# Semaphore ordering of the rotary-embedding and head-norm stage of the self-attention block on the vector engine, with reused scratch slots

A Trainium2 kernel in raw Bass, reviewed for correctness before it was run.

## The reference

~~~python
import numpy as np
import jax
import jax.numpy as jnp
def _softmax(x, axis=-1):
    return jax.nn.softmax(x, axis=axis)
def _gelu(x):
    return jax.nn.gelu(x, approximate=True)
def _silu(x):
    return jax.nn.silu(x)
def _sigmoid(x):
    return jax.nn.sigmoid(x)
def _layernorm(x, axis=-1, eps=1e-05):
    m = jnp.mean(x, axis=axis, keepdims=True)
    v = jnp.var(x, axis=axis, keepdims=True)
    return (x - m) / jnp.sqrt(v + eps)
def _scatter_add(tgt, idx, src, axis=0):
    return tgt.at[idx].add(src)
def _segment_sum(src, seg, n):
    return jax.ops.segment_sum(src, seg, n)
kernel_name = 'mk_perceiver_d1_seqx_r2_6ea839'
def setup_inputs(seed: int=0):
    np.random.seed(seed)
    _w = jnp.asarray
    def _rec_inputs():
        import jax
        import jax.numpy as jnp
        _rk = jax.random.key(seed)
        x = -9.806e-05 + 1 * jax.random.normal(jax.random.fold_in(_rk, 1), (1, 512, 512), jnp.float32)
        _lenS = 512 - jax.random.randint(jax.random.fold_in(_rk, 7), (1,), 0, max(1, 512 // 4) + 1, jnp.int32)
        _lenS2 = 8192 - jax.random.randint(jax.random.fold_in(_rk, 8), (1,), 0, max(1, 8192 // 4) + 1, jnp.int32)
        _ctx_1024P = jax.random.normal(jax.random.fold_in(_rk, 11), (1, 16, 512), jnp.float32)
        _ctx_1024c = jax.random.dirichlet(jax.random.fold_in(_rk, 511), 0.3 * jnp.ones((16,), jnp.float32), (1, 8192))
        _ctx_1024t = jnp.einsum('bsk,bkd->bsd', _ctx_1024c, _ctx_1024P)
        _ctx_1024t = _ctx_1024t * jax.lax.rsqrt(jnp.mean(jnp.square(_ctx_1024t)) + 1e-12) * 0.953939
        ctx_1024 = -1.52775e-05 + 0.999936 * (_ctx_1024t + 0.3 * jax.random.normal(jax.random.fold_in(_rk, 611), (1, 8192, 512), jnp.float32))
        return (x, ctx_1024)
    x, ctx_1024 = _rec_inputs()
    def _L0_xattn_setup():
        import jax, jax.numpy as jnp
        import numpy as np
        EPS = 1e-06
        NUM_ITERS = 3
        def rmsnorm(x, w, eps=EPS):
            return x * jax.lax.rsqrt(jnp.mean(x * x, axis=-1, keepdims=True) + eps) * w
        def gru_cell(x, h, wi, wh, bi, bh):
            d = h.shape[-1]
            gi = jnp.einsum('...d,ed->...e', x, wi) + bi
            gh = jnp.einsum('...d,ed->...e', h, wh) + bh
            ir, iz, inn = (gi[..., :d], gi[..., d:2 * d], gi[..., 2 * d:])
            hr, hz, hn = (gh[..., :d], gh[..., d:2 * d], gh[..., 2 * d:])
            r = jax.nn.sigmoid(ir + hr)
            z = jax.nn.sigmoid(iz + hz)
            n = jnp.tanh(inn + r * hn)
            return (1.0 - z) * n + z * h
        key = jax.random.key(seed)
        ks = jax.random.split(key, 12)
        B, K, M, d = (8, 64, 2048, 512)
        s = 0.02
        return {'slots': jax.random.normal(ks[0], (B, K, d), jnp.float32), 'P': jax.random.normal(ks[1], (B, M, d), jnp.float32), 'Wq': jax.random.normal(ks[2], (d, d), jnp.float32) * s, 'Wk': jax.random.normal(ks[3], (d, d), jnp.float32) * s, 'Wv': jax.random.normal(ks[4], (d, d), jnp.float32) * s, 'gru_wi': jax.random.normal(ks[5], (3 * d, d), jnp.float32) * s, 'gru_wh': jax.random.normal(ks[6], (3 * d, d), jnp.float32) * s, 'gru_bi': jax.random.normal(ks[7], (3 * d,), jnp.float32) * s, 'gru_bh': jax.random.normal(ks[8], (3 * d,), jnp.float32) * s, 'slot_norm_w': jnp.ones((d,), jnp.float32), 'input_norm_w': jnp.ones((d,), jnp.float32)}
    _L0_xattn_all = _L0_xattn_setup()
    _L0_xattn_in = {k: v for k, v in _L0_xattn_all.items() if k in ('Wq', 'Wk', 'Wv', 'gru_wi', 'gru_wh', 'gru_bi', 'gru_bh', 'slot_norm_w', 'input_norm_w')}
    del _L0_xattn_all
    def _L0_attn_setup():
        import jax, jax.numpy as jnp
        import numpy as np
        EPS = 1e-06
        ROPE_BASE = 10000.0
        def _rope(t):
            B, T, H, D = t.shape
            half = D // 2
            inv_freq = 1.0 / ROPE_BASE ** (jnp.arange(0, half, dtype=jnp.float32) * 2.0 / D)
            ang = jnp.arange(T, dtype=jnp.float32)[:, None] * inv_freq[None, :]
            cos = jnp.cos(ang)[None, :, None, :]
            sin = jnp.sin(ang)[None, :, None, :]
            x1, x2 = (t[..., :half], t[..., half:])
            return jnp.concatenate([x1 * cos - x2 * sin, x2 * cos + x1 * sin], axis=-1)
        def _rmsnorm(t, w):
            ms = jnp.mean(t * t, axis=-1, keepdims=True)
            return t * jax.lax.rsqrt(ms + EPS) * w
        key = jax.random.key(seed)
        k1, k2, k3 = jax.random.split(key, 3)
        B, T, C, H = (2, 1024, 512, 16)
        D = C // H
        s = 1.0 / np.sqrt(C)
        return {'x': jax.random.normal(k1, (B, T, C), dtype=jnp.float32), 'w_qkv': jax.random.normal(k2, (3 * C, C), dtype=jnp.float32) * s, 'w_out': jax.random.normal(k3, (C, C), dtype=jnp.float32) * s, 'q_norm_w': jnp.ones((D,), dtype=jnp.float32), 'k_norm_w': jnp.ones((D,), dtype=jnp.float32)}
    _L0_attn_all = _L0_attn_setup()
    _L0_attn_in = {k: v for k, v in _L0_attn_all.items() if k in ('w_qkv', 'w_out', 'q_norm_w', 'k_norm_w')}
    del _L0_attn_all
    def _L0_ffn_setup():
        import jax, jax.numpy as jnp
        import numpy as np
        B, T, D_MODEL = (4, 1024, 512)
        N_EXPERTS, TOP_K, D_EXPERT = (6, 2, 256)
        QUANT_TEMP = 0.3
        _ANCHOR_IDS = [63, 6, 0, 18, 45, 27]
        def _q6_idx_to_vertex(idx):
            bits = [idx >> 5 - b & 1 for b in range(6)]
            return [2.0 * b - 1.0 for b in bits]
        def _anchors():
            return jnp.asarray(np.array([_q6_idx_to_vertex(i) for i in _ANCHOR_IDS], dtype=np.float32))
        def _router(x, proj_w, anchors, routing_temp):
            z = jnp.einsum('btd,ed->bte', x, proj_w)
            q = jnp.tanh(z / QUANT_TEMP)
            dot = jnp.einsum('btd,ed->bte', q, anchors)
            hamming = (6.0 - dot) * 0.5
            logits = -hamming / jnp.clip(routing_temp, 0.1)
            topk_logits, topk_idx = jax.lax.top_k(logits, TOP_K)
            topk_w = jax.nn.softmax(topk_logits, axis=-1)
            onehot = jax.nn.one_hot(topk_idx, N_EXPERTS, dtype=x.dtype)
            expert_weights = jnp.einsum('btke,btk->bte', onehot, topk_w)
            return (expert_weights, q)
        key = jax.random.key(seed)
        k_x, k_p, k_w1, k_w2 = jax.random.split(key, 4)
        x = jax.random.normal(k_x, (B, T, D_MODEL), dtype=jnp.float32)
        proj_w = jax.random.normal(k_p, (6, D_MODEL), dtype=jnp.float32) * 0.02
        anchors = _anchors()
        routing_temp = jnp.array(1.0, dtype=jnp.float32)
        s1 = 1.0 / np.sqrt(D_MODEL)
        s2 = 1.0 / np.sqrt(D_EXPERT)
        w1 = jax.random.uniform(k_w1, (N_EXPERTS, D_MODEL, D_EXPERT), jnp.float32, -s1, s1)
        w2 = jax.random.uniform(k_w2, (N_EXPERTS, D_EXPERT, D_MODEL), jnp.float32, -s2, s2)
        return {'x': x, 'proj_w': proj_w, 'anchors': anchors, 'routing_temp': routing_temp, 'w1': w1, 'w2': w2}
    _L0_ffn_all = _L0_ffn_setup()
    _L0_ffn_in = {k: v for k, v in _L0_ffn_all.items() if k in ('proj_w', 'anchors', 'routing_temp', 'w1', 'w2')}
    del _L0_ffn_all
    return {'x': x, 'ctx_1024': ctx_1024, 'L0_xattn_Wq': _L0_xattn_in['Wq'], 'L0_xattn_Wk': _L0_xattn_in['Wk'], 'L0_xattn_Wv': _L0_xattn_in['Wv'], 'L0_xattn_gru_wi': _L0_xattn_in['gru_wi'], 'L0_xattn_gru_wh': _L0_xattn_in['gru_wh'], 'L0_xattn_gru_bi': _L0_xattn_in['gru_bi'], 'L0_xattn_gru_bh': _L0_xattn_in['gru_bh'], 'L0_xattn_slot_norm_w': _L0_xattn_in['slot_norm_w'], 'L0_xattn_input_norm_w': _L0_xattn_in['input_norm_w'], 'L0_attn_w_qkv': _L0_attn_in['w_qkv'], 'L0_attn_w_out': _L0_attn_in['w_out'], 'L0_attn_q_norm_w': _L0_attn_in['q_norm_w'], 'L0_attn_k_norm_w': _L0_attn_in['k_norm_w'], 'L0_ffn_proj_w': _L0_ffn_in['proj_w'], 'L0_ffn_anchors': _L0_ffn_in['anchors'], 'L0_ffn_routing_temp': _L0_ffn_in['routing_temp'], 'L0_ffn_w1': _L0_ffn_in['w1'], 'L0_ffn_w2': _L0_ffn_in['w2']}
def reference(x, ctx_1024, L0_xattn_Wq, L0_xattn_Wk, L0_xattn_Wv, L0_xattn_gru_wi, L0_xattn_gru_wh, L0_xattn_gru_bi, L0_xattn_gru_bh, L0_xattn_slot_norm_w, L0_xattn_input_norm_w, L0_attn_w_qkv, L0_attn_w_out, L0_attn_q_norm_w, L0_attn_k_norm_w, L0_ffn_proj_w, L0_ffn_anchors, L0_ffn_routing_temp, L0_ffn_w1, L0_ffn_w2):
    import jax
    import jax.numpy as jnp
    def _L0_xattn_ref(slots, P, Wq, Wk, Wv, gru_wi, gru_wh, gru_bi, gru_bh, slot_norm_w, input_norm_w):
        import jax, jax.numpy as jnp
        import numpy as np
        EPS = 1e-06
        NUM_ITERS = 3
        def rmsnorm(x, w, eps=EPS):
            return x * jax.lax.rsqrt(jnp.mean(x * x, axis=-1, keepdims=True) + eps) * w
        def gru_cell(x, h, wi, wh, bi, bh):
            d = h.shape[-1]
            gi = jnp.einsum('...d,ed->...e', x, wi) + bi
            gh = jnp.einsum('...d,ed->...e', h, wh) + bh
            ir, iz, inn = (gi[..., :d], gi[..., d:2 * d], gi[..., 2 * d:])
            hr, hz, hn = (gh[..., :d], gh[..., d:2 * d], gh[..., 2 * d:])
            r = jax.nn.sigmoid(ir + hr)
            z = jax.nn.sigmoid(iz + hz)
            n = jnp.tanh(inn + r * hn)
            return (1.0 - z) * n + z * h
        d = slots.shape[-1]
        scale = d ** (-0.5)
        Pn = rmsnorm(P, input_norm_w)
        k_proj = jnp.einsum('bmd,ed->bme', Pn, Wk)
        v_proj = jnp.einsum('bmd,ed->bme', Pn, Wv)
        for _ in range(NUM_ITERS):
            sn = rmsnorm(slots, slot_norm_w)
            q = jnp.einsum('bkd,ed->bke', sn, Wq)
            scores = jnp.einsum('bkd,bmd->bkm', q, k_proj) * scale
            attn = jax.nn.softmax(scores, axis=-2)
            attn = attn / (jnp.sum(attn, axis=-1, keepdims=True) + EPS)
            updates = jnp.einsum('bkm,bmd->bkd', attn, v_proj)
            slots = gru_cell(updates, slots, gru_wi, gru_wh, gru_bi, gru_bh)
        return slots
    def _L0_attn_ref(x, w_qkv, w_out, q_norm_w, k_norm_w):
        import jax, jax.numpy as jnp
        import numpy as np
        EPS = 1e-06
        ROPE_BASE = 10000.0
        def _rope(t):
            B, T, H, D = t.shape
            half = D // 2
            inv_freq = 1.0 / ROPE_BASE ** (jnp.arange(0, half, dtype=jnp.float32) * 2.0 / D)
            ang = jnp.arange(T, dtype=jnp.float32)[:, None] * inv_freq[None, :]
            cos = jnp.cos(ang)[None, :, None, :]
            sin = jnp.sin(ang)[None, :, None, :]
            x1, x2 = (t[..., :half], t[..., half:])
            return jnp.concatenate([x1 * cos - x2 * sin, x2 * cos + x1 * sin], axis=-1)
        def _rmsnorm(t, w):
            ms = jnp.mean(t * t, axis=-1, keepdims=True)
            return t * jax.lax.rsqrt(ms + EPS) * w
        B, T, C = x.shape
        H = 16
        D = C // H
        qkv = x @ w_qkv.T
        q, k, v = jnp.split(qkv, 3, axis=-1)
        q = q.reshape(B, T, H, D)
        k = k.reshape(B, T, H, D)
        v = v.reshape(B, T, H, D)
        q = _rmsnorm(_rope(q), q_norm_w)
        k = _rmsnorm(_rope(k), k_norm_w)
        scale = 1.0 / np.sqrt(D)
        attn = jnp.einsum('bqhd,bkhd->bhqk', q, k) * scale
        causal = jnp.tril(jnp.ones((T, T), dtype=bool))
        attn = jnp.where(causal[None, None], attn, -jnp.inf)
        attn = jax.nn.softmax(attn, axis=-1)
        out = jnp.einsum('bhqk,bkhd->bqhd', attn, v).reshape(B, T, C)
        return out @ w_out.T
    def _L0_ffn_ref(x, proj_w, anchors, routing_temp, w1, w2):
        import jax, jax.numpy as jnp
        import numpy as np
        B, T, D_MODEL = (4, 1024, 512)
        N_EXPERTS, TOP_K, D_EXPERT = (6, 2, 256)
        QUANT_TEMP = 0.3
        _ANCHOR_IDS = [63, 6, 0, 18, 45, 27]
        def _q6_idx_to_vertex(idx):
            bits = [idx >> 5 - b & 1 for b in range(6)]
            return [2.0 * b - 1.0 for b in bits]
        def _anchors():
            return jnp.asarray(np.array([_q6_idx_to_vertex(i) for i in _ANCHOR_IDS], dtype=np.float32))
        def _router(x, proj_w, anchors, routing_temp):
            z = jnp.einsum('btd,ed->bte', x, proj_w)
            q = jnp.tanh(z / QUANT_TEMP)
            dot = jnp.einsum('btd,ed->bte', q, anchors)
            hamming = (6.0 - dot) * 0.5
            logits = -hamming / jnp.clip(routing_temp, 0.1)
            topk_logits, topk_idx = jax.lax.top_k(logits, TOP_K)
            topk_w = jax.nn.softmax(topk_logits, axis=-1)
            onehot = jax.nn.one_hot(topk_idx, N_EXPERTS, dtype=x.dtype)
            expert_weights = jnp.einsum('btke,btk->bte', onehot, topk_w)
            return (expert_weights, q)
        expert_weights, q = _router(x, proj_w, anchors, routing_temp)
        h = jax.nn.gelu(jnp.einsum('btd,edh->bteh', x, w1))
        out = jnp.einsum('bteh,ehd,bte->btd', h, w2, expert_weights)
        return out
    x = x + _L0_xattn_ref(_layernorm(x, axis=-1), ctx_1024, L0_xattn_Wq, L0_xattn_Wk, L0_xattn_Wv, L0_xattn_gru_wi, L0_xattn_gru_wh, L0_xattn_gru_bi, L0_xattn_gru_bh, L0_xattn_slot_norm_w, L0_xattn_input_norm_w)
    x = x + _L0_attn_ref(_layernorm(x, axis=-1), L0_attn_w_qkv, L0_attn_w_out, L0_attn_q_norm_w, L0_attn_k_norm_w)
    x = x + _L0_ffn_ref(_layernorm(x, axis=-1), L0_ffn_proj_w, L0_ffn_anchors, L0_ffn_routing_temp, L0_ffn_w1, L0_ffn_w2)
    return x
_drawn_inputs = setup_inputs
def setup_inputs(seed=0):
    import zlib
    import numpy as np
    out = dict(_drawn_inputs(seed))
    spreads = {'L0_xattn_slot_norm_w': (1.0, 0.6),
     'L0_xattn_input_norm_w': (1.0, 0.6),
     'L0_attn_q_norm_w': (1.0, 0.6),
     'L0_attn_k_norm_w': (1.0, 0.6)}
    factors = {'L0_xattn_Wq': 6.695, 'L0_xattn_Wk': 7.821, 'L0_xattn_gru_bh': 4.411}
    for name, (base, spread) in spreads.items():
        noise = np.random.default_rng([zlib.crc32(name.encode()), seed]).standard_normal(out[name].shape)
        drawn = base * np.exp(spread * noise) if base else spread * noise
        out[name] = jnp.asarray(drawn.astype(out[name].dtype))
    for name, factor in factors.items():
        out[name] = (out[name] * factor).astype(out[name].dtype)
    return out
~~~

## The kernel before

This version failed with a data race:

~~~text
RaceCondition: Single-core race (core 0)
WRITE(wr) without proper synchronization with prior op READ(wr) which is DVE instruction #1362, but this WRITE is only synchronized with DVE instructions through #1361.
Prior Instruction I-2360 : DVE TensorTensor wait:S[rope_step]>=3 out=[dt.float32@wr_set:[[3584, 128], [1, 512]]] in=[dt.float32@wr_set:[[3584, 128], [1, 512]], dt.float32@wr_set+1024:[[3584, 128], [1, 512]]] op=AluOpType.add  update:S[qk_rot]++1
Current Instruction I-2363 : DVE TensorTensor out=[dt.float32@wr_set+1024:[[3584, 128], [32, 16], [1, 16]]] in=[dt.float32@bank1_set+16:[[512, 128], [32, 16], [1, 16]], dt.float32@sm_set+235:[[491, 128], [0, 16], [1, 16]]] op=AluOpType.mult  update:S[rope_step]++1
~~~

Parts that the change does not touch are left out, as marked.

~~~python
from contextlib import ExitStack
import numpy as np
import concourse.bass as bass
from concourse import mybir
F32 = mybir.dt.float32
F16 = mybir.dt.float16
BF16 = mybir.dt.bfloat16
ALU = mybir.AluOpType
ACT = mybir.ActivationFunctionType
AX = mybir.AxisListType
P = 128
D = 512
C = D // P
K = 512
TT = K // P
M = 8192
NT = M // P
NG = 16
RING = NT // NG
ITERS = 3
H = 16
HD = D // H
HG = H // 4
NE = 6
DE = 256
TOPK = 2
EPS = 1e-6
LN_EPS = 1e-5
QUANT_TEMP = 0.3
SCALE = float(D) ** -0.5
ATT_SCALE = float(HD) ** -0.5
S_X = 2.0 ** 10
S_A = 2.0 ** 15
S_W = 2.0 ** 15
TINY = 1e-30
QK_UNITS = C
GATE_UNITS = 6 * C
UNITS = QK_UNITS + GATE_UNITS
WRING = 7
assert UNITS % WRING == 0 and NT % RING == 0 and NG >= 3
BI, BH, WSLOT, WIN = 0, 12, 24, 28
QW, KW, TEMP, ANCH = 32, 33, 34, 35
LOWER = ANCH + 36
COS = LOWER + 36
SIN = COS + TT * HD
IDENT = SIN + TT * HD
SMALL = IDENT + P
PARTS3 = ((0, 0), (0, 1), (1, 0))
def slot_kernel(nc, x, ctx, wq, wk, wv, wi_t, wh_u, win_b, small, half, wqkv_t, wout_t, w1_t, w2,
                proj_t, out):
    stack = ExitStack()
    with stack:
        def sb(name, shape, dt=F32):
            return stack.enter_context(nc.sbuf_tensor(name, shape, dt))
        def sem(name):
            return stack.enter_context(nc.semaphore(name))
        pt_dram = nc.dram_tensor("pt_scratch", (NT, P, 2 * C * P), F16, kind="Internal").ap()
        wu_dram = nc.dram_tensor("weight_units", (UNITS, P, 2 * C * P), F16, kind="Internal").ap()
# ... lines 59 to 87 left out
        GU = C * P
# ... lines 89 to 107 left out
        TAIL_W = C * 4 * D + 12 * GU + 12 * D
        TAIL_TILES = TAIL_W // D
# ... lines 110 to 117 left out
        ps = [stack.enter_context(nc.psum_tensor(f"bank{i}", [P, 512], F32)) for i in range(8)]
        U = ps[0:4]
        SC = ps[4:6]
        TP = ps[6:8]
        RED, BC = ps[7], ps[7]
# ... lines 123 to 170 left out
        qkv_mm, qkv_kept = sem("qkv_mm"), sem("qkv_kept")
        rope_sq, head_ms, head_r, qk_set = sem("rope_sq"), sem("head_ms"), sem("head_r"), sem("qk_set")
        qk_turned, qk_kept = sem("qk_turned"), sem("qk_kept")
        s_mm, s_max, s_exp, p_set, p_turned, p_kept, pv_mm, att_kept = (
# ... lines 175 to 180 left out
        NS = len(steps)
        LEAD = 3
        LEAD_T = 3
        LEAD_S = RING
# ... lines 185 to 189 left out
        gb = sb("gb", [P, 3 * C])
        qk_rot = sem("qk_rot")
        def TPB(j):
            return j % 2
# ... lines 194 to 275 left out
        def _(pool):
# ... lines 277 to 288 left out
            def iteration(it, first):
# ... lines 290 to 297 left out
                def add(g, j):
                    T = it * NT + g * RING + j
# ... lines 300 to 334 left out
        def _(act):
# ... lines 336 to 369 left out
            def iteration(it, first):
# ... lines 371 to 422 left out
                for a in range(C):
# ... lines 424 to 430 left out
                    A = GB(a)
# ... lines 432 to 434 left out
                    act.activation(ea[:, 1], A[1][:, :], ACT.Tanh, bias=gb[:, C + a:C + a + 1],
                                   scale=st[:, 27:28]).then_inc(tanh_z, 1)
                    act.wait_ge(n_in_set, n + 1)
                    act.activation(ea[:, 3], ea[:, 2], ACT.Tanh, bias=sm[:, BI + 8 + a:BI + 9 + a]).then_inc(tanh_n, 1)
                act.wait_ge(unit_used, it * UNITS + UNITS - 3)
                for c in range(C):
                    act.wait_ge(h_new, C * it + c + 1)
                    split_high(hs[:, 0, c], h32[:, c], S_X, slots_high)
            iterations(act, iteration)
            for i in range(2 * TT):
                act.wait_ge(qk_rot, i + 1)
                act.activation(rope_t[:, 3 + i % 2], rope_t[:, i % 2], ACT.Square).then_inc(rope_sq, 1)
            for n in range(NS):
                _, _, i = steps[n]
                w = (i + 1) * P
                act.wait_ge(s_max, n + 1)
                act.activation(ea[:, n % 4, 0:w], ps[n % 4][:, 0:w], ACT.Exp, bias=st[:, 56 + n % 4:57 + n % 4],
                               accum_out=st[:, 60 + n % 4:61 + n % 4]).then_inc(s_exp, 1)
                if n >= 2:
                    keep_pT(act, n - 2)
            for n in range(NS - 2, NS):
                keep_pT(act, n)
            act.wait_ge(z_mm, 1)
            act.activation(rope_t[:, 0, 0:TT * NE], ps[0][:, 0:TT * NE], ACT.Tanh, scale=1 / QUANT_TEMP).then_inc(z_tanh, 1)
            act.wait_ge(l_sub, 1)
            act.activation(rope_t[:, 2, 128:128 + TT * NE], rope_t[:, 2, 64:64 + TT * NE], ACT.Exp).then_inc(l_exp, 1)
            for q in range(12):
                act.wait_ge(h_mm, q + 1)
                if q >= 2:
                    act.wait_ge(hw_set, q - 1)
                act.activation(ea[:, q % 2], ps[4 + q % 2][:, :], ACT.Gelu_apprx_tanh).then_inc(h_act, 1)
        @block.vector
        def _(dve):
            count = [0]
            def step(ins):
                count[0] += 1
                ins.then_inc(vec, 1)
                dve.wait_ge(vec, count[0])
            def split_low(dst, src, scale, high, done):
                dve.scalar_tensor_tensor(dst, src, scale, high, ALU.mult, ALU.subtract).then_inc(done, 1)
            def layer_norm(src, dst, n, done):
                for i in range(TT):
                    step(dve.bn_stats(st[:, 96:102], src[:, i]))
                    step(dve.bn_aggr(st[:, 102:104], st[:, 96:102]))
                    step(dve.tensor_copy(st[:, 4 + i:5 + i], st[:, 102:103]))
                    ins = dve.tensor_scalar(st[:, 8 + i:9 + i], st[:, 103:104], LN_EPS, None, ALU.add)
                    if i < TT - 1:
                        step(ins)
                ins.then_inc(ln_stats, 1)
                dve.wait_ge(pool_pow, n)
                for i in range(TT):
                    dve.tensor_scalar(dst[:, i], src[:, i], st[:, 4 + i:5 + i], st[:, 12 + i:13 + i],
                                      ALU.subtract, ALU.mult).then_inc(done, 1)
            dve.wait_ge(x_in, 16)
            layer_norm(x_s, x_s, 1, x_normed)
            dve.wait_ge(consts_in, 48)
            dve.tensor_copy(identb, ident).then_inc(identb_set, 1)
            for c in range(C):
                dve.wait_ge(wqk_mm, c + 1)
                dve.wait_ge(wqk_in, 48)
                dve.scalar_tensor_tensor(wqk[:, c], ps[c][:, :], sm[:, WSLOT + c:WSLOT + c + 1], winb,
                                         ALU.mult, ALU.mult).then_inc(wqk_kept, 1)
            step(dve.tensor_tensor(gb[:, 0:8], sm[:, BI:BI + 8], sm[:, BH:BH + 8], ALU.add))
            step(dve.tensor_scalar(gb[:, 0:8], gb[:, 0:8], 0.5, None, ALU.mult))
            step(dve.tensor_scalar(gb[:, 8:12], sm[:, BH + 8:BH + 12], 0.5, None, ALU.mult))
            for c in range(C):
                dve.wait_ge(slots_high, c + 1)
                split_low(hs[:, 1, c], h32[:, c], S_X, hs[:, 0, c], slots_low)
            dve.wait_ge(norm_sum, 1)
            dve.tensor_scalar(st[:, 16:17], ps[0][:, 0:1], S_W ** -2, TINY, ALU.mult, ALU.add).then_inc(norm_in, 1)
            dve.wait_ge(pool_pow, 2)
            step(dve.reciprocal(st[:, 22:23], st[:, 18:19]))
            step(dve.tensor_scalar(st[:, 25:26], st[:, 22:23], SCALE * S_W / S_X ** 2, None, ALU.mult))
            step(dve.tensor_scalar(st[:, 28:29], st[:, 25:26], -1.0, None, ALU.mult))
            dve.tensor_copy(st[:, 24:25], st[:, 18:19]).then_inc(scales_set, 1)
            for u in range(QK_UNITS):
                dve.wait_ge(unit_high, u + 1)
                split_low(wr[:, u, 1], wqk[:, :, u * P:(u + 1) * P], st[:, 24:25], wr[:, u, 0], unit_low)
            dve.wait_ge(gate_sq, GATE_UNITS)
            dve.reduce_sum(st[:, 21:22], st[:, 56:56 + GATE_UNITS], AX.X).then_inc(gate_sq_sum, 1)
            dve.wait_ge(norm_sum, 2)
            dve.tensor_scalar(st[:, 17:18], ps[0][:, 8:9], S_W ** -2, TINY, ALU.mult, ALU.add).then_inc(norm_in, 1)
            dve.wait_ge(pool_pow, 3)
            step(dve.reciprocal(st[:, 23:24], st[:, 19:20]))
            step(dve.tensor_scalar(st[:, 29:30], st[:, 23:24], 1 / S_X, None, ALU.mult))
            step(dve.tensor_scalar(st[:, 27:28], st[:, 23:24], 0.5 / S_X, None, ALU.mult))
            dve.tensor_copy(st[:, 26:27], st[:, 19:20]).then_inc(scales_set, 1)
            dve.wait_ge(scales_set, 2)
            for u in range(QK_UNITS, UNITS):
                g = u - QK_UNITS
                dve.wait_ge(unit_high, u + 1)
                split_low(wr[:, u % WRING, 1], w_all[:, g // 6, g % 6], st[:, 26:27], wr[:, u % WRING, 0], unit_low)
            def iteration(it, first):
                def spread(n):
                    for i in range(TT):
                        dve.tensor_scalar(diag[:, i], ident, st[:, 36 + i:37 + i], None, ALU.mult).then_inc(diag_set, 1)
                    dve.wait_ge(bc_mm, 2 * it + n + 1)
                    dve.tensor_copy(rb[:, :], BC[:, :]).then_inc(bc_kept, 1)
                    dve.wait_ge(bc_kept, 2 * it + n + 1)
                dve.wait_ge(sum_mm, 2 * it + 1)
                dve.tensor_scalar(st[:, 32:36], RED[:, 0:TT], 1 / D, EPS, ALU.mult, ALU.add).then_inc(sum_in, 1)
                dve.wait_ge(factor, it + 1)
                spread(0)
                for f in range(C):
                    dve.wait_ge(unit_used, it * UNITS + f + 1)
                    dve.scalar_tensor_tensor(ea[:, f], U[f][:, :], 1 / S_W, rb[:, :], ALU.mult, ALU.mult).then_inc(q_kept, 1)
                    dve.wait_ge(q_high, C * it + f + 1)
                    dve.tensor_tensor(qu[:, 1, f], ea[:, f], qu[:, 0, f], ALU.subtract).then_inc(q_low, 1)
                def prepare(g, j):
                    t = g * RING + j
                    dve.wait_ge(row_r, t + 1)
                    dve.tensor_scalar(pn_tile(t, 0), cx[:, j], st[:, 48 + j:49 + j], None, ALU.mult).then_inc(part_high, 1)
                    dve.wait_ge(part_high, t + 1)
                    split_low(pn_tile(t, 1), cx[:, j], st[:, 48 + j:49 + j], pn_tile(t, 0), part_low)
                def maximum(g, j):
                    T, b = it * NT + g * RING + j, j % 2
                    dve.wait_ge(scored, T + 1)
                    dve.reduce_max(st[:, 88 + b:89 + b], SC[b][:, :], AX.X).then_inc(maxed, 1)
                    dve.wait_ge(maxed, T + 1)
                    dve.tensor_scalar(st[:, 80 + b:81 + b], st[:, 88 + b:89 + b], st[:, 28:29], None, ALU.mult)\
                        .then_inc(nmaxed, 1)
                def weights(g, j):
                    T, b = it * NT + g * RING + j, j % 2
                    dve.wait_ge(exped, T + 1)
                    dve.reciprocal(st[:, 90 + b:91 + b], st[:, 84 + b:85 + b]).then_inc(recip, 1)
                    dve.wait_ge(recip, T + 1)
                    dve.wait_ge(acc_done, T + it + 1)
                    dve.tensor_scalar(ea[:, 2 + b], ea[:, b], st[:, 90 + b:91 + b], S_A, ALU.mult, ALU.mult)\
                        .then_inc(attn_set, 1)
                    dve.wait_ge(attn_high, T + 1)
                    dve.tensor_tensor(ah[:, b, 1], ea[:, 2 + b], ah[:, b, 0], ALU.subtract).then_inc(attn_low, 1)
                def plain(g, j):
                    maximum(g, j)
                    weights(g, j)
                def full(g, j):
                    maximum(g, j)
                    prepare(*ahead(g, j, LEAD_T))
                    weights(g, j)
                if first:
                    for j in range(LEAD_T):
                        prepare(0, j)
                    tiles(dve, full, 0, NG - 1)
                    for j in range(RING):
                        maximum(NG - 1, j)
                        if j + LEAD_T < RING:
                            prepare(NG - 1, j + LEAD_T)
                        weights(NG - 1, j)
                else:
                    tiles(dve, plain)
                dve.wait_ge(sum_mm, 2 * it + 2)
                dve.tensor_scalar(st[:, 32:36], RED[:, 0:TT], EPS * S_A, None, ALU.add).then_inc(gru_step, 1)
                dve.wait_ge(gru_step, 2 * it + 1)
                dve.reciprocal(st[:, 36:40], st[:, 32:36]).then_inc(gru_step, 1)
                dve.wait_ge(gru_step, 2 * it + 2)
                spread(1)
                for c in range(C):
                    dve.tensor_tensor(ea[:, c], U[c][:, :], rb[:, :], ALU.mult).then_inc(u_kept, 1)
                    dve.wait_ge(u_high, C * it + c + 1)
                    dve.tensor_tensor(qu[:, 1, c], ea[:, c], qu[:, 0, c], ALU.subtract).then_inc(u_low, 1)
                for a in range(C):
                    n = C * it + a
                    A = GB(a)
                    unit = it * UNITS + QK_UNITS + 6 * a
                    dve.wait_ge(unit_used, unit + 3)
                    dve.wait_ge(tanh_r, n + 1)
                    dve.tensor_scalar(ea[:, 2], A[2][:, :], st[:, 27:28], gb[:, 8 + a:9 + a], ALU.mult, ALU.add).then_inc(hid_set, 1)
                    dve.wait_ge(hid_set, 2 * n + 1)
                    dve.scalar_tensor_tensor(ea[:, 2], ea[:, 0], 1.0, ea[:, 2], ALU.add, ALU.mult).then_inc(hid_set, 1)
                    dve.wait_ge(hid_set, 2 * n + 2)
                    dve.wait_ge(unit_used, unit + 6)
                    dve.scalar_tensor_tensor(ea[:, 2], A[3][:, :], st[:, 29:30], ea[:, 2], ALU.mult, ALU.add).then_inc(n_in_set, 1)
                    dve.wait_ge(tanh_n, n + 1)
                    dve.wait_ge(tanh_z, n + 1)
                    dve.tensor_tensor(ea[:, 2], h32[:, a], ea[:, 3], ALU.subtract).then_inc(z_step, 1)
                    dve.wait_ge(z_step, 2 * n + 1)
                    dve.scalar_tensor_tensor(ea[:, 2], ea[:, 1], 1.0, ea[:, 2], ALU.add, ALU.mult).then_inc(z_step, 1)
                    dve.wait_ge(z_step, 2 * n + 2)
                    dve.scalar_tensor_tensor(h32[:, a], ea[:, 2], 0.5, ea[:, 3], ALU.mult, ALU.add).then_inc(h_new, 1)
                for c in range(C):
                    dve.wait_ge(slots_high, C * (it + 1) + c + 1)
                    split_low(hs[:, 1, c], h32[:, c], S_X, hs[:, 0, c], slots_low)
            iterations(dve, iteration)
            dve.wait_ge(x1_in, 16)
            for i in range(TT):
                dve.wait_ge(back_turned, i + 1)
                dve.tensor_tensor(x1[:, i], x1[:, i], ps[i][:, :], ALU.add).then_inc(x1_set, 1)
            dve.wait_ge(x1_set, TT)
            layer_norm(x1, xn, 4, xn_set)
            for c in range(C):
                dve.wait_ge(xn_turned, c + 1)
                dve.tensor_copy(xnT[:, c], ps[4 + c][:, :]).then_inc(xnT_set, 1)
            def rotate(n):
                i, w = n // 2, n % 2
                src = ps[(3 * i + w) % 8][:, :]
                cos = sm[:, COS + i * HD:COS + (i + 1) * HD].unsqueeze(1).to_broadcast([P, H, HD])
                sn = sm[:, SIN + i * HD:SIN + (i + 1) * HD].rearrange("p (s d) -> p s d", s=2)
                sh = src.rearrange("p (h s d) -> p h s d", h=H, s=2)
                sw = rope_t[:, 2].rearrange("p (h s d) -> p h s d", h=H, s=2)
                rot = rope_t[:, n % 2]
                dve.wait_ge(qkv_mm, 3 * i + w + 1)
                dve.tensor_tensor(rot.rearrange("p (h d) -> p h d", h=H), src.rearrange("p (h d) -> p h d", h=H),
                                  cos, ALU.mult).then_inc(rope_step, 1)
                for s in range(2):
                    dve.tensor_tensor(sw[:, :, s], sh[:, :, 1 - s], sn[:, s].unsqueeze(1).to_broadcast([P, H, HD // 2]),
                                      ALU.mult).then_inc(rope_step, 1)
                dve.wait_ge(rope_step, 3 * n + 3)
                dve.tensor_tensor(rot, rot, rope_t[:, 2], ALU.add).then_inc(qk_rot, 1)
                if w == 1:
                    dve.wait_ge(qkv_mm, 3 * i + 3)
                    dve.tensor_copy(v_n[:, i], ps[(3 * i + 2) % 8][:, :]).then_inc(qkv_kept, 1)
            def head_norm(n):
                dst, o = (q_n, k_n)[n % 2][:, n // 2], (n % 2) * 64
                ms, r = rope_t[:, 5, o:o + H], rope_t[:, 5, o + 16:o + 16 + H]
                dve.wait_ge(rope_sq, n + 1)
                dve.reduce_sum(ms, rope_t[:, 3 + n % 2].rearrange("p (h d) -> p h d", h=H), AX.X).then_inc(head_sum, 1)
                dve.wait_ge(head_sum, n + 1)
                dve.tensor_scalar(ms, ms, 1 / HD, EPS, ALU.mult, ALU.add).then_inc(head_ms, 1)
            def head_scale(n):
                dst, o = (q_n, k_n)[n % 2][:, n // 2], (n % 2) * 64
                r = rope_t[:, 5, o + 16:o + 16 + H]
                dve.wait_ge(head_r, n + 1)
                dve.tensor_tensor(dst.rearrange("p (h d) -> p h d", h=H), rope_t[:, n % 2].rearrange("p (h d) -> p h d", h=H),
                                  r.unsqueeze(2).to_broadcast([P, H, HD]), ALU.mult).then_inc(qk_set, 1)
            for n in range(2 * TT + 1):
                if n < 2 * TT:
                    if n >= 2:
                        head_scale(n - 2)
                    rotate(n)
                if n >= 1:
                    head_norm(n - 1)
            head_scale(2 * TT - 2)
            head_scale(2 * TT - 1)
            step(dve.tensor_scalar(st[:, 52:53], sm[:, QW:QW + 1], sm[:, KW:KW + 1], ATT_SCALE, ALU.mult, ALU.mult))
            for n in range(2 * HG):
                dve.wait_ge(qk_turned, n + 1)
                if n < HG:
                    dve.tensor_scalar(qT[:, n], ps[n][:, :], st[:, 52:53], None, ALU.mult).then_inc(qk_kept, 1)
                else:
                    dve.tensor_copy(kT[:, n - HG], ps[n][:, :]).then_inc(qk_kept, 1)
            def s_maximum(n):
                w = (steps[n][2] + 1) * P
                dve.wait_ge(s_mm, n + 1)
                dve.tensor_reduce(st[:, 56 + n % 4:57 + n % 4], ps[n % 4][:, 0:w], AX.X, ALU.max, negate=True).then_inc(s_max, 1)
            def s_normal(n):
                w = (steps[n][2] + 1) * P
                dve.wait_ge(s_exp, n + 1)
                step(dve.reciprocal(st[:, 72 + n % 2:73 + n % 2], st[:, 60 + n % 4:61 + n % 4]))
                dve.tensor_scalar(ea[:, n % 4, 0:w], ea[:, n % 4, 0:w], st[:, 72 + n % 2:73 + n % 2], None, ALU.mult)\
                    .then_inc(p_set, 1)
            def keep_att(hg):
                dve.wait_ge(pv_mm, 16 * hg + 16)
                dve.tensor_copy(attT[:, hg], ps[6 + hg % 2][:, :]).then_inc(att_kept, 1)
            for n in range(NS + 1):
                if n < NS:
                    s_maximum(n)
                if n >= 1:
                    s_normal(n - 1)
                if n >= 24 and (n - 24) % 16 == 0:
                    keep_att((n - 24) // 16)
            keep_att(HG - 1)
            for i in range(TT):
                dve.wait_ge(o_mm, i + 1)
                dve.tensor_tensor(x1[:, i], x1[:, i], ps[i][:, :], ALU.add).then_inc(x1_set, 1)
            dve.wait_ge(x1_set, 2 * TT)
            layer_norm(x1, xn, 5, xn_set)
            for c in range(C):
                dve.wait_ge(xn_turned, C + c + 1)
                dve.tensor_copy(xnT[:, c], ps[4 + c][:, :]).then_inc(xnT_set, 1)
            dve.tensor_copy(pick, ident[0:NE, 0:NE].unsqueeze(2).to_broadcast([NE, NE, P])).then_inc(pick_set, 1)
            q_r = rope_t[:, 0, 0:TT * NE].rearrange("p (t d) -> p t d", t=TT)
            prod = rope_t[:, 1, 0:TT * NE * NE].rearrange("p (t e d) -> p t e d", t=TT, e=NE)
            logit = rope_t[:, 2, 0:TT * NE]
            lg = logit.rearrange("p (t e) -> p t e", t=TT)
            top = rope_t[:, 2, 192:192 + TT]
            gt_, eq_ = (rope_t[:, 3, o:o + TT * NE * NE].rearrange("p (t e d) -> p t e d", t=TT, e=NE) for o in (0, 160))
            rank = rope_t[:, 3, 320:320 + TT * NE]
            shifted = rope_t[:, 2, 64:64 + TT * NE]
            ex = rope_t[:, 2, 128:128 + TT * NE]
            step(dve.tensor_scalar(st[:, 53:54], sm[:, TEMP:TEMP + 1], 0.1, None, ALU.max))
            step(dve.reciprocal(st[:, 54:55], st[:, 53:54]))
            step(dve.tensor_scalar(st[:, 54:55], st[:, 54:55], 0.5, None, ALU.mult))
            anch = sm[:, ANCH:ANCH + NE * NE].rearrange("p (e d) -> p e d", e=NE)
            lower = sm[:, LOWER:LOWER + NE * NE].rearrange("p (e d) -> p e d", e=NE)
            full4 = [P, TT, NE, NE]
            dve.wait_ge(z_tanh, 1)
            step(dve.tensor_tensor(prod, q_r.unsqueeze(2).to_broadcast(full4), anch.unsqueeze(1).to_broadcast(full4), ALU.mult))
            step(dve.reduce_sum(logit, prod.rearrange("p t e d -> p (t e) d"), AX.X))
            step(dve.tensor_scalar(logit, logit, -6.0, st[:, 54:55], ALU.add, ALU.mult))
            l_e, l_j = lg.unsqueeze(3).to_broadcast(full4), lg.unsqueeze(2).to_broadcast(full4)
            step(dve.tensor_tensor(gt_, l_j, l_e, ALU.is_gt))
            step(dve.tensor_tensor(eq_, l_j, l_e, ALU.is_equal))
            step(dve.tensor_tensor(eq_, eq_, lower.unsqueeze(1).to_broadcast(full4), ALU.mult))
            step(dve.tensor_tensor(gt_, gt_, eq_, ALU.add))
            step(dve.reduce_sum(rank, gt_.rearrange("p t e d -> p (t e) d"), AX.X))
            step(dve.tensor_scalar(rank, rank, float(TOPK), None, ALU.is_lt))
            step(dve.reduce_max(top, lg, AX.X))
            dve.tensor_tensor(shifted.rearrange("p (t e) -> p t e", t=TT), lg, top.unsqueeze(2).to_broadcast([P, TT, NE]),
                              ALU.subtract).then_inc(l_sub, 1)
            dve.wait_ge(l_exp, 1)
            step(dve.tensor_tensor(ex, ex, rank, ALU.mult))
            step(dve.reduce_sum(top, ex.rearrange("p (t e) -> p t e", t=TT), AX.X))
            step(dve.reciprocal(top, top))
            dve.tensor_tensor(shifted.rearrange("p (t e) -> p t e", t=TT), ex.rearrange("p (t e) -> p t e", t=TT),
                              top.unsqueeze(2).to_broadcast([P, TT, NE]), ALU.mult).then_inc(w_set, 1)
            dve.wait_ge(w_turned, 1)
            dve.tensor_copy(rb[0:NE, :], ps[6][0:NE, :]).then_inc(wT_kept, 1)
            for q in range(12):
                dve.wait_ge(h_act, q + 1)
                dve.wait_ge(wb_mm, q // 2 + 1)
                dve.tensor_tensor(hw_s[:, q], ea[:, q % 2], ps[6 + (q // 2) % 2][:, :], ALU.mult).then_inc(hw_set, 1)
            for i in range(TT):
                dve.wait_ge(y_mm, i + 1)
                dve.tensor_tensor(x1[:, i], x1[:, i], ps[i][:, :], ALU.add).then_inc(y_set, 1)
        @block.tensor
        def _(pe):
            def mm(o, w, r, start=True, stop=True, **kw):
                return pe.matmul(o, w, r, start=start, stop=stop, **kw)
            def turn(o, i):
                return pe.transpose(o, i, ident)
            pe.wait_ge(wqk_in, 48)
            for c in range(C):
                for k in range(C):
                    ins = mm(ps[c][:, :], wq_s[:, k, c * P:(c + 1) * P], wk_s[:, k, :], k == 0, k == C - 1)
                ins.then_inc(wqk_mm, 1)
            def gate_product(n):
                c, gt = n // 3, n % 3
                if n >= 4:
                    pe.wait_ge(g_kept, n - 3)
                for k in range(C):
                    ins = mm(ps[4 + n % 4][:, :], wv_s[:, k, c * P:(c + 1) * P], wiT[:, k, gt * D:(gt + 1) * D], k == 0, k == C - 1)
                ins.then_inc(g_mm, 1)
            pe.wait_ge(wv_in, 16)
            pe.wait_ge(wi_in, 16)
            for n in range(3):
                gate_product(n)
            pe.wait_ge(x_normed, TT)
            pe.wait_ge(consts_in, 48)
            for c in range(C):
                pe.wait_ge(wqk_kept, c + 1)
                for i in range(TT):
                    ins = turn(ps[c][:, i * P:(i + 1) * P], x_s[:, i, c * P:(c + 1) * P])
                ins.then_inc(x_turned, 1)
            for n in range(3, 6):
                gate_product(n)
            pe.wait_ge(ones_set, 1)
            pe.wait_ge(wqk_sq, 1)
            pe.wait_ge(slots_copied, 1)
            mm(ps[0][:, 0:1], ones[:, :], st[:, 20:21]).then_inc(norm_sum, 1)
            for n in range(6, 12):
                gate_product(n)
            pe.wait_ge(gate_sq_sum, 1)
            pe.wait_ge(norm_in, 1)
            mm(ps[0][:, 8:9], ones[:, :], st[:, 21:22]).then_inc(norm_sum, 1)
            def iteration(it, first):
                def unit_product(u, bank, move, starts, stops):
                    pe.wait_ge(unit_in[u % WRING], it * (16 * (UNITS // WRING)) + 16 * (u // WRING + 1))
                    for c in range(C):
                        for pi, (a, b) in enumerate(PARTS3):
                            ins = mm(bank[:, :], wr[:, u % WRING, a, c, :], move[:, b, c, :],
                                     starts and c == 0 and pi == 0, stops and c == C - 1 and pi == 2)
                    ins.then_inc(unit_used, 1)
                def slot_sums(col):
                    for i in range(TT):
                        cs = col(i)
                        for m, src in enumerate(cs):
                            ins = mm(RED[:, i:i + 1], src, ones[:, 0:1], m == 0, m == len(cs) - 1)
                    ins.then_inc(sum_mm, 1)
                def broadcast(n):
                    pe.wait_ge(diag_set, TT * (2 * it + n + 1))
                    mm(BC[:, :], ones[:, :], diag[:, :, :].rearrange("p a b -> p (a b)")).then_inc(bc_mm, 1)
                pe.wait_ge(slots_high, C * (it + 1))
                pe.wait_ge(slots_low, C * (it + 1))
                pe.wait_ge(slot_sq, it + 1)
                slot_sums(lambda i: [ea[:, c, i * P:(i + 1) * P] for c in range(C)])
                for f in range(C):
                    unit_product(f, U[f], hs, True, True)
                    if f == 1:
                        broadcast(0)
                pe.wait_ge(q_high, C * (it + 1))
                pe.wait_ge(q_low, C * (it + 1))
                pe.wait_ge(bc_kept, 2 * it + 1)
                def turn_tile(g, j):
                    t = g * RING + j
                    pe.wait_ge(part_low, t + 1)
                    for a in range(2):
                        for c in range(C):
                            ins = pe.transpose(TP[j % 2][:, :].bitcast(F16)[:, (a * C + c) * P:(a * C + c + 1) * P],
                                               pn_w(t, a, c), ident16)
                    ins.then_inc(turned, 1)
                def scores(g, j):
                    if first:
                        pe.wait_ge(kept, g * RING + j + 1)
                    else:
                        pe.wait_ge(pt_in[j], (it - 1) * (16 * NG) + (16 * g + 16))
                    for c in range(C):
                        for pi, (a, b) in enumerate(PARTS3):
                            ins = mm(SC[j % 2][:, :], pt[:, j, a, c, :], qu[:, b, c, :], c == 0 and pi == 0, c == C - 1 and pi == 2)
                    ins.then_inc(scored, 1)
                def update(g, j, last=False):
                    t = g * RING + j
                    pe.wait_ge(attn_high, it * NT + t + 1)
                    pe.wait_ge(attn_low, it * NT + t + 1)
                    for c in range(C):
# ... lines 838 to 869 left out
                for a in range(C):
                    B = GB(a)
# ... lines 872 to 904 left out
            for i in range(TT):
                for w in range(3):
                    n = 3 * i + w
                    if n >= 8:
                        m = n - 8
                        pe.wait_ge(qk_set, 2 * (m // 3) + min(m % 3 + 1, 2))
                        if m % 3 == 2:
                            pe.wait_ge(qkv_kept, m // 3 + 1)
                    for c in range(C):
                        ins = mm(ps[n % 8][:, :], xnT[:, c, i * P:(i + 1) * P], wqkv_s[:, c, w * D:(w + 1) * D], c == 0, c == C - 1)
                    ins.then_inc(qkv_mm, 1)
            pe.wait_ge(qk_set, 2 * TT)
            pe.wait_ge(qkv_kept, TT)
            for n in range(2 * HG):
# ... lines 919 to 1006 left out
_INS = ['x', 'ctx', 'wq', 'wk', 'wv', 'wi_t', 'wh_u', 'win_b', 'small', 'half', 'wqkv_t', 'wout_t', 'w1_t', 'w2', 'proj_t']
def layouts(x, ctx_1024, L0_xattn_Wq, L0_xattn_Wk, L0_xattn_Wv, L0_xattn_gru_wi, L0_xattn_gru_wh,
# ... lines 1009 to 1022 left out
    small = np.concatenate([
        cols(L0_xattn_gru_bi, 12), cols(L0_xattn_gru_bh, 12), cols(L0_xattn_slot_norm_w, C), cols(L0_xattn_input_norm_w, C),
        np.tile(f(L0_attn_q_norm_w), 4)[:, None], np.tile(f(L0_attn_k_norm_w), 4)[:, None], rows(L0_ffn_routing_temp),
# ... lines 1026 to 1035 left out
def kernel(**inputs):
# ... lines 1037 to 1041 left out
    for name in _INS:
        a = np.ascontiguousarray(laid[name])
        arrays[f"in_{name}"] = a
        args.append(nc.dram_tensor(f"in_{name}", a.shape, mybir.dt.from_np(a.dtype), kind="ExternalInput").ap())
    args.append(nc.dram_tensor("out_0", (1, K, D), F32, kind="ExternalOutput").ap())
# ... lines 1047 to 1050 left out
~~~

## The change

The vector engine rotates q and k for each token tile, the scalar engine squares the result, the pool engine takes the inverse root, and the vector engine scales the heads, in a software pipeline over eight steps with two rotating buffers and one shared swap buffer. The change orders the reuse of those buffers. A rotation waits for the head scaling that last read its buffer, and the swap products wait for the previous rotation's final add, while the cosine product can still be issued ahead of that second wait.

~~~diff
--- before.py
+++ after.py
@@ -631,10 +631,14 @@
                 sh = src.rearrange("p (h s d) -> p h s d", h=H, s=2)
                 sw = rope_t[:, 2].rearrange("p (h s d) -> p h s d", h=H, s=2)
                 rot = rope_t[:, n % 2]
                 dve.wait_ge(qkv_mm, 3 * i + w + 1)
+                if n >= 2:
+                    dve.wait_ge(qk_set, n - 1)
                 dve.tensor_tensor(rot.rearrange("p (h d) -> p h d", h=H), src.rearrange("p (h d) -> p h d", h=H),
                                   cos, ALU.mult).then_inc(rope_step, 1)
+                if n >= 1:
+                    dve.wait_ge(qk_rot, n)
                 for s in range(2):
                     dve.tensor_tensor(sw[:, :, s], sh[:, :, 1 - s], sn[:, s].unsqueeze(1).to_broadcast([P, H, HD // 2]),
                                       ALU.mult).then_inc(rope_step, 1)
                 dve.wait_ge(rope_step, 3 * n + 3)
~~~

## The check

The check is the build for the chip, then a run in the instruction-level simulator with its race detector on. The run must end, and the outputs must be finite and agree with the reference within bounds. The ways it can end:

A. it passes
B. a data race: two accesses to the same memory (SBUF, PSUM or DRAM) that nothing orders, a PSUM bank conflict among them
C. a semaphore race: a wait that different increments can meet, or an increment or clear that is not ordered with a wait and can change what the wait sees
D. deadlock or hang: instructions wait on each other for ever, whether the build finds the cycle, the simulator stops, or the run times out
E. NaN or inf turns up in an output or on the way
F. wrong values: finite, but they differ from the reference by more than the check allows
G. a read of memory that was never written or still holds another tile's data, or an access out of bounds
H. the build refuses the kernel: no space, an operand or instruction that the hardware rules do not allow, or a check of the builder such as low-precision accumulation
I. the chip stops the program with an error

## The review, before the run

The change adds only waits, so values and shapes are those of the earlier build. The questions are whether the waits order every reuse, whether they can block, and whether the code after the old failure point is sound.

**Swap buffer `rope_t[:, 2]`.** It is written by the two `sw` products and read by `dve.tensor_tensor(rot, rot, rope_t[:, 2], ALU.add).then_inc(qk_rot, 1)`. The add of `rotate(n-1)` is the n-th `qk_rot` increment. `dve.wait_ge(qk_rot, n)` stands before the `sw` writes, so the reported write is ordered. The read after write uses `rope_step >= 3*n+3`, with three increments per trip.

**Rotation buffers `rope_t[:, n % 2]`.** The last reader before `rotate(n)` is `head_scale(n-2)`, which is `qk_set` increment n-1 and was issued just before. `dve.wait_ge(qk_set, n - 1)` covers it. The ACT Square of step n-2 is covered by `dve.wait_ge(rope_sq, n + 1)` inside `head_norm(n-2)`, issued in trip n-1. The old add into that slot reaches DVE through `qk_rot`, `rope_sq` and `head_ms`/`head_r`.

**Square slots `rope_t[:, 3 + i % 2]`.** ACT waits only for `qk_rot >= i+1`. That add belongs to `rotate(i)`, which waited for `qk_set >= i-1`. `head_scale(i-2)` waited for `head_r`, after the `reduce_sum` of `head_norm(i-2)`. The overwrite is therefore ordered.

**Slot 5, `ms` and `r`.** `head_norm(n)` runs in trip n+1, after `head_scale(n-2)` waited for `head_r >= n-1`, so the pool has finished with `ms` of n-2. The pool's write of `r` for n follows `head_ms` n+1, which comes after `head_scale(n-2)` on DVE. The pool body is not shown.

**PSUM banks.** Twelve products use eight banks. Products 8 to 11 wait for `qk_set` >= 1, 2, 2, 3, with product 10 also waiting for `qkv_kept >= 1`. Each value follows the reads of the bank's old product. The transposes into `ps[0..7]` wait for `qk_set >= 8` and `qkv_kept >= 4`.

**Deadlock.** Each new wait names an instruction already issued earlier on DVE. `head_scale(0)` needs only products up to 3, and `head_scale(2)` comes after `rotate(3)`, which needs product 6. Product 12 needs `qk_set >= 3`, reached in trip 4. There is no cycle. The drain gives `head_norm(7)`, `head_scale(6)` and `head_scale(7)`, making eight `qk_set` increments.

**Attention tail.** `s_maximum(n)` reuses `st[:, 56 + n % 4]` after `s_normal(n-4)` saw its exp. The reciprocal slot `72 + n % 2` is guarded by the `step` in `s_normal(n-1)`, which follows the scaling that read the slot. ACT overwrites `ea[:, n % 4]` after `keep_pT(n-4)`; that helper's waits are hidden. `keep_att` at n = 24, 40, 56 and at the end gives four copies.

**Router and experts.** Nearly every dependent DVE operation is stepped, and the `l_sub`/`l_exp` pair covers the exchange with ACT. The gelu buffer reuse waits for `hw_set >= q-1`, which matches the product that read slot q-2.

**Numerics.** The swapped half uses `sh[:, :, 1 - s]` with per-half sine columns, which fits the reference if the first half carries the minus sign. Folding q weight, k weight and `ATT_SCALE` into one factor per channel is right for a dot product. The tanh form of the gates reduces to `z*h + (1-z)*n`.

**Least trust.** The earlier run stopped at the second rotation, so that run did not exercise `head_scale`, attention, experts or the final comparison. The aliases of `q_n`, `k_n`, `qT`, `attT` and `hw_s`, and most PE waits there, are in lines left out.

Chances: A 0.66, B 0.16, C 0.02, D 0.03, E 0.02, F 0.07, G 0.02, H 0.01, I 0.01.

Forecast: A

## The result

The version passed the check.

## Why

The earlier failure fixes the place. The reported read, with `wait:S[rope_step]>=3`, is the add of `rotate(0)`, since 3 * 0 + 3 = 3. The write reads `bank1_set+16` and `sm_set+235`. `rotate(1)` uses `ps[(0 + 1) % 8]`, the half `1 - s` = 1 starts 16 columns in, and SIN is 107 + 128 = 235. It is therefore the first swap product of `rotate(1)`, overwriting `rope_t[:, 2]` while the vector engine had not waited for the add that reads it.

**Swap buffer.** `dve.wait_ge(qk_rot, n)` now stands before both `sw` products. The add of `rotate(n-1)` makes the n-th increment, so trip 1 waits for 1 and trip 7 for 7. A wait for n - 1 would be 0 in trip 1 and leave the reported race. A wait for n + 1 would name the add of the same trip. The wait stands before that add on the same in-order queue, so the queue would stop (both not run).

**Rotation buffers.** `head_scale(n - 2)` reads `rope_t[:, n % 2]` and is issued just before `rotate(n)`, whose cosine product overwrites that slot. `dve.wait_ge(qk_set, n - 1)` covers it: increment n - 1 belongs to `head_scale(n - 2)`. In trip 2 the product waits on `qkv_mm` for 4, and the tensor engine computes the first eight products of this stage without waiting on `qk_set`, so no other printed wait orders that pair. Repairing only the swap buffer would have left the same kind of hazard one trip later (not run). Asking for n would wait on `head_scale(n - 1)`, which comes later on the same queue (not run).

**Read after write.** `dve.wait_ge(rope_step, 3 * n + 3)` covers the three products of each trip. The new waits change no increment, so this count still holds.

**Square slots and row statistics.** The reduction of `head_norm(i - 2)` has finished before `head_ms` is raised. `head_scale(i - 2)` waits for `head_r`, so `rotate(i)` is issued only after that. The scalar engine's next Square into the slot waits for the add of `rotate(i)`.

**PSUM banks.** Counting from zero, products 8 to 11 wait for `qk_set` of 1, 2, 2 and 3, and product 10 also for `qkv_kept` of 1. Each value comes after the last read of the bank's old content.

**Progress.** Both new waits name instructions placed earlier on the vector queue. The twelfth product needs `qk_set` of 3, raised by `head_scale(2)` in trip 4, and is first needed by the value copy in trip 7. Hence the printed waits show no cycle through the new ones.

The pass shows that the stages after the old stopping point run cleanly and that the values agree. Both waits came in one change, so the runs do not separate them: the swap wait rests on the race report, the other on the code. The pool engine's root and several helpers are in lines left out; the pass covers them, but their ordering cannot be explained here.

## On a chip

The Trainium skill's page "VectorE: DVE Perf Modes" reports stale data on trn2 for a same-engine read after a write with no semaphore; the race here was a write after a read, so whether the earlier version would have gone wrong on a chip is not settled. Nothing shown is a chip run of either version; the result there and the time the added waits cost are open.

## The review in hindsight

The forecast was right. The deciding step was to treat the two waits as two separate hazards and count each against its last reader: "The add of `rotate(n-1)` is the n-th `qk_rot` increment" and, for the rotation slots, "`qk_set` increment n-1 and was issued just before". The deadlock check then held because each new wait names an instruction already issued on the same queue.

One small flaw is the numbering. The PSUM paragraph counts products from zero ("Products 8 to 11"), while the deadlock paragraph counts from one ("Product 12 needs `qk_set >= 3`"), though both speak of the same last product. The arithmetic is right, but a reader can easily check the wrong bank. For the router the review named the `l_sub`/`l_exp` exchange, but "Nearly every dependent DVE operation is stepped" lists no pairs on the vector engine; the two unstepped writes of `shifted` raise `l_sub` and `w_set`, and the wait on `w_set` is in lines left out.

## What to carry to other kernels

When a race report names one reused buffer in a software pipeline, list every buffer that the same loop reuses and find the last reader of each before repairing only the reported one. Program order on the vector engine did not satisfy this race detector, so there a write over a buffer needs a wait or an explicit drain that orders it after that reader. Check each new wait for off-by-one in both directions: one too low leaves the first trip open, and one too high can name an instruction that stands later on the same queue.
